# A change to a kernel

A Trainium2 kernel in Tile. Each change is traced through the code before it is run; then its result is given, and at the end why.

## The inputs

The reference program's inputs, by name, type and shape:

~~~text
x: float32 [12500, 64]
src: int32 [412500]
dst: int32 [412500]
edge_weight1: float32 [412500, 1]
L0_gnn_W1: float32 [64, 64]
L0_gnn_b1: float32 [64]
L0_gnn_W2: float32 [64, 64]
L0_gnn_b2: float32 [64]
L1_gnn_eW1: float32 [129, 128]
L1_gnn_eb1: float32 [128]
L1_gnn_eW2: float32 [128, 128]
L1_gnn_eb2: float32 [128]
L1_gnn_nW1: float32 [192, 128]
L1_gnn_nb1: float32 [128]
L1_gnn_nW2: float32 [128, 64]
L1_gnn_nb2: float32 [64]
~~~

## The kernel

This version passes the check below. Parts that the changes do not touch are left out, as marked.

~~~python
from contextlib import ExitStack
import numpy as np
import concourse.bass as bass
import concourse.tile as tile
from concourse import mybir
from concourse._compat import with_exitstack
FT = mybir.dt.float32
BF = mybir.dt.bfloat16
F16 = mybir.dt.float16
F8 = mybir.dt.float8e4
I32 = mybir.dt.int32
AF = mybir.ActivationFunctionType
OP = mybir.AluOpType
AX = mybir.AxisListType
PSUM = bass.MemoryType.PSUM
DRAM = bass.MemoryType.DRAM
NN, NE, C = 12500, 412500, 64
BL = 125
NB = 100
NQ = 25
WC = 35
WE = WC * 128
# ... lines 23 to 30 stand in the diff
GP, GT = 125, 100
class Fast:
    def __init__(self, tc, nc, prm, out, ctx, nq=NQ):
        self.tc, self.nc, self.prm, self.out, self.ctx, self.nq = tc, nc, prm, out, ctx, nq
        self.cst = ctx.enter_context(tc.tile_pool(name="cst", bufs=1))
        self.dram = ctx.enter_context(tc.tile_pool(name="dram", bufs=1, space=DRAM))
    def consts(self):
        nc, cst = self.nc, self.cst
# ... lines 39 to 42 left out
        self.identb = cst.tile([128, 128], BF, name="identb")
        nc.vector.tensor_copy(self.identb, self.ident)
        self.identh = cst.tile([128, 128], F16, name="identh")
        nc.vector.tensor_copy(self.identh, self.ident)
# ... lines 47 to 49 left out
        self.onesb = cst.tile([128, 1], BF, name="onesb")
# ... lines 51 to 54 left out
        self.lower = self.ee.tile([128, 128], F16, name="lower")
        self.upper = self.ee.tile([128, 128], F16, name="upper")
# ... lines 57 to 61 left out
        self.io_b = self.ee.tile([128, NBK, 4], BF, name="io_b")
        io(self.io_b, [[1, NBK], [0, 4]])
        self.io_s = self.ee.tile([128, 128, 4], BF, name="io_s")
        io(self.io_s[:, :, 0:4:2], [[1, 128], [0, 2]])
        io(self.io_s[:, :, 1:4:2], [[-1, 128], [0, 2]], base=127)
        self.io_d = cst.tile([128, 250, 4], BF, name="io_d")
# ... lines 68 to 74 left out
    def windows(self):
        nc, tc, prm = self.nc, self.tc, self.prm
        rows = prm["dst"].rearrange("(p r) -> p r", r=3300)
        with tc.tile_pool(name="win", bufs=1) as wp, tc.tile_pool(name="winp", bufs=1, space=PSUM) as ps:
            rs = wp.tile([125, 1], I32, name="rs")
            nc.sync.dma_start(rs, rows[:, 0:1])
# ... lines 81 to 89 left out
            nc.vector.tensor_reduce(out=cnt, in_=lt, axis=AX.X, op=OP.add)
            nc.vector.tensor_scalar(cnt, cnt, -1.0, 0.0, op0=OP.add, op1=OP.max)
            ci = wp.tile([NB, 1], I32, name="ci")
            nc.vector.tensor_copy(ci, cnt)
            row = wp.tile([NB, 3300], I32, name="row")
            nc.gpsimd.indirect_dma_start(out=row, out_offset=None, in_=rows,
                                         in_offset=bass.IndirectOffsetOnAxis(ap=ci[:, 0:1], axis=0))
# ... lines 97 to 99 left out
            nc.vector.tensor_reduce(out=c2, in_=rf, axis=AX.X, op=OP.add)
# ... lines 101 to 105 left out
            self.r0 = self.ee.tile([1, NB], I32, name="r0i")
            nc.vector.tensor_copy(self.r0, pt)
            self.r1 = self.ee.tile([1, NB], I32, name="r1i")
# ... lines 109 to 115 left out
    def load_windows(self, q):
        nc = self.nc
        si = self.pp.tile([128, 4, WC], I32, name="si", bufs=2)
        di = self.pp.tile([128, 4, WC], I32, name="di", bufs=2)
        for c in range(4):
            db = 4 * q + c
            r = self.offset(self.r0, db)
            nc.sync.dma_start(si[:, c, :], self.prm["src"][bass.ds(r, WE)].rearrange("(p j) -> p j", j=WC))
            self.last = nc.sync.dma_start(di[:, c, :], self.prm["dst"][bass.ds(r, WE)].rearrange("(p j) -> p j", j=WC))
        return si, di
    def edge_fields(self, q, si, di):
        nc, pp = self.nc, self.pp
        V = nc.vector
        f = lambda n, dt=FT: pp.tile([128, WC, 4], dt, name=n, bufs=1)
# ... lines 130 to 132 left out
        V.tensor_tensor(out=e, in0=sf, in1=df, op=OP.is_equal)
# ... lines 134 to 137 left out
        V.scalar_tensor_tensor(e, dl, 122.0, e, op0=OP.is_lt, op1=OP.mult)
        V.tensor_tensor(out=t, in0=self.c_s, in1=sb, op=OP.subtract)
        V.tensor_tensor(out=t, in0=t, in1=e, op=OP.mult)
        V.tensor_tensor(out=sb, in0=sb, in1=t, op=OP.add)
        V.tensor_scalar(t, dl, 0.0, None, op0=OP.is_ge)
        V.scalar_tensor_tensor(t, dl, float(BL), t, op0=OP.is_lt, op1=OP.mult)
        V.scalar_tensor_tensor(sb, sb, 1.0, t, op0=OP.add, op1=OP.mult)
        bk = self.bk_all[:, q]
        V.tensor_scalar(bk, sb, -1.0, None, op0=OP.add)
        fl = pp.tile([128, WC, 2, 4], BF, name="ef_f", bufs=2)
        V.tensor_scalar(fl[:, :, 0, :], sf, 1.0, None, op0=OP.add)
        V.tensor_tensor(out=fl[:, :, 1, :], in0=dl, in1=self.c_d, op=OP.add)
        return bk, fl
    def bucket_onehot(self, bk, j):
        oh = self.pp.tile([128, NBK, 4], BF, name="oh", bufs=4)
# ... lines 153 to 155 left out
    def slot_onehot(self, rk, j):
        ohr = self.pp.tile([128, 128, 4], BF, name="ohr", bufs=3)
        self.nc.vector.tensor_tensor(out=ohr, in0=rk[:, j, :].unsqueeze(1).to_broadcast([128, 128, 4]), in1=self.io_s,
                                     op=OP.is_equal)
        return ohr
    def prep(self, q):
        nc = self.nc
        st = {}
        def fields():
# ... lines 165 to 168 left out
            st["bk"], st["fl"] = self.edge_fields(q, *self.loaded.pop(q))
            st["R"] = self.ps_r.tile([128, NBK * 4], FT, name="R")
# ... lines 171 to 173 left out
        def rank_mm(j):
            nc.tensor.matmul(st["R"], self.lower, st["oh"][j].rearrange("p b c -> p (b c)"), start=(j == 0), stop=False,
                             skip_group_check=True)
        def rank_rest(j):
            nc.tensor.matmul(st["R"], self.upper, st["oh"][j].rearrange("p b c -> p (b c)"), start=False,
                             stop=False, skip_group_check=True)
        def scatter(j):
            v = st["v"].pop(j).rearrange("p f b c -> p (f b) c")
            ohr = st["ohr"].pop(j)
# ... lines 183 to 185 left out
        def step(j):
            rk = self.rk_all[:, q]
# ... lines 188 to 190 left out
            rf = self.pp.tile([128, 4], FT, name="rf", bufs=3)
            nc.vector.tensor_reduce(out=rf, in_=st["R"].rearrange("p (b c) -> p c b", c=4), axis=AX.X, op=OP.max)
# ... lines 193 to 195 left out
            nc.vector.tensor_scalar(rk[:, j, :], rf, -MARK, None, op0=OP.add)
# ... lines 197 to 200 left out
            st["ohr"][j] = self.slot_onehot(rk, j)
            v = self.pp.tile([128, 2, NBK, 4], BF, name="v", bufs=3)
            nc.vector.tensor_tensor(out=v, in0=oh.unsqueeze(1).to_broadcast([128, 2, NBK, 4]),
                                    in1=st["fl"][:, j].unsqueeze(2).to_broadcast([128, 2, NBK, 4]), op=OP.mult)
            st["v"][j] = v
            del st["oh"][j]
        def finish():
            scatter(WC - 1)
            F = self.pp.tile([128, 2, 2, NBK], BF, name="F", bufs=2)
            nc.vector.tensor_copy(F, st["S"].rearrange("p k (f b) -> p k f b", f=2))
            nc.vector.tensor_copy(self.sfield[:, 2 * q:2 * q + 2, :], F[:, :, 0, :])
# ... lines 212 to 217 stand in the diff
        V = nc.vector
        t = self.pp.tile([128, 2, NBK], BF, name="vt", bufs=1)
        V.tensor_scalar(t[:, :, 0:NB], F[:, :, 1, 0:NB], self.slot_lo, None, op0=OP.is_ge)
        V.tensor_scalar(t[:, :, NB:NBK], F[:, :, 1, NB:NBK], 0.5, None, op0=OP.is_ge)
        V.scalar_tensor_tensor(t[:, :, 0:NB], F[:, :, 1, 0:NB], self.slot_hi, t[:, :, 0:NB], op0=OP.is_le, op1=OP.mult,
                               accum_out=self.placed[:, 2 * q:2 * q + 1])
        V.scalar_tensor_tensor(t[:, :, NB:NBK], F[:, :, 1, NB:NBK], 250.5, t[:, :, NB:NBK], op0=OP.is_le, op1=OP.mult,
# ... lines 225 to 236 stand in the diff
        V.tensor_tensor(out=t, in0=a, in1=a, op=OP.mult)
        V.tensor_tensor(out=s, in0=b, in1=b, op=OP.mult)
# ... lines 239 to 244 stand in the diff
        for k in range(2):
# ... lines 246 to 296 stand in the diff
                    s, d = self.ss_b[k], self.sd_b[k]
                    V.tensor_tensor(out=s[:, 0:125, :], in0=self.sfield[:, 2 * q + k, NB:NBK].unsqueeze(1).to_broadcast([128, 125, 2]),
                                    in1=self.io_d[:, 0:125, 0:2], op=OP.is_equal)
                    V.tensor_tensor(out=d[:, 0:250, :], in0=D[:, k, NB:NBK].unsqueeze(1).to_broadcast([128, 250, 2]),
                                    in1=self.io_d[:, :, 0:2], op=OP.is_equal)
                    st["ss"].append(s)
                    st["sd"].append(d)
            return steps
        def blocks(g, between):
            ohs, ohd = st.pop(g)
            m = g // 5
            a = self.a_b[(q * 5 + m) % len(self.a_b)]
            for i in range(4):
# ... lines 310 to 316 stand in the diff
                    nc.tensor.matmul(p[:126, k * 251:(k + 1) * 251], st["ss"][k][:, :, i % 2], st["sd"][k][:, :, i % 2],
                                     start=False, stop=True, skip_group_check=True)
# ... lines 319 to 324 stand in the diff
                V.tensor_copy(t, a[0:125, :, 250:507:256].rearrange("p s k -> p k s"))
                n = q * 5 + m
                V.tensor_reduce(out=self.most[0:125, n:n + 1], in_=t, axis=AX.XY, op=OP.max)
                V.tensor_tensor(out=t[:, 0], in0=t[:, 0], in1=t[:, 1], op=OP.add)
                dv = self.deg_s[:, 20 * m:20 * m + 20]
                V.tensor_tensor(out=dv, in0=dv, in1=t[:, 0], op=OP.add)
        def pass1(g, i):
            if g == 0 and i == 0:
                st["E"] = self.ps_p.tile([128, 512], FT, name="E")
            a = self.a_b[(q * 5 + g // 5) % len(self.a_b)]
            nc.tensor.matmul(st["E"][:, 0:500], self.hp[0:125, 4 * g + i, :],
                             a[0:125, (g % 5) * 4 + i, :].rearrange("p (k n) -> p k n", k=2)[:, :, 0:250],
                             start=(g == 0 and i == 0), stop=(g == NQ - 1 and i == 3))
        def evac():
            st["et"] = self.fp.tile([128, 500], FT, name="et", bufs=1)
            nc.scalar.activation(st["et"], st["E"][:, 0:500], AF.Copy)
            st["rowt"] = self.pp.tile([NB, 512], F8, name="rowt", bufs=2)
            nc.sync.dma_start(st["rowt"], self.a_d[:, 125, q, :])
        def fold1():
            rowt = st["rowt"].rearrange("p (k n) -> p k n", k=2)[:, :, 0:250]
            rc = self.pp.tile([NB, 2, 250], BF, name="rc", bufs=1)
            V.tensor_copy(rc, rowt)
            V.tensor_reduce(out=self.most[0:NB, 5 * NQ + q:5 * NQ + q + 1], in_=rc, axis=AX.XY, op=OP.max)
# ... lines 348 to 356 left out
        steps = []
        for g in range(NQ + LAG):
            def step(g=g):
# ... lines 360 to 362 left out
                near = onehots(g + 1) if g + 1 < NQ else []
                def between(i):
                    if g >= LAG:
                        pass1(g - LAG, i)
                    for f in near[len(near) * i // 4:len(near) * (i + 1) // 4]:
                        f()
                if g < NQ:
# ... lines 370 to 375 left out
            steps.append(step)
        steps.append(evac)
        return steps, fold1
# ... lines 379 to 386 left out
        V = self.nc.vector
        V.tensor_copy(parts[:, :, 0:64], v)
        V.tensor_tensor(out=parts[:, :, 64:128], in0=v, in1=parts[:, :, 0:64], op=OP.subtract)
    def fold_norm(self, et, q, parts):
        V = self.nc.vector
        pm = self.fold(et, self.w_id, "p")
        es = self.fp.tile([125, 4, 64], FT, name="es", bufs=1)
        V.tensor_tensor(out=es, in0=pm, in1=self.inv_d[:, 4 * q:4 * q + 4].unsqueeze(2).to_broadcast([125, 4, 64]), op=OP.mult)
        self.split(es, parts[0:125, 4 * q:4 * q + 4, :])
    def ln_relu(self, pool, x, h, n):
        nc = self.nc
        V = nc.vector
# ... lines 399 to 402 left out
        V.tensor_reduce(out=s, in_=x, axis=AX.X, op=OP.add)
        V.tensor_scalar(s, s, 1.0 / C, None, op0=OP.mult)
        V.tensor_tensor(out=h, in0=x, in1=bc(s), op=OP.subtract)
        nc.scalar.activation(sq, h, AF.Square)
        V.tensor_reduce(out=v, in_=sq, axis=AX.X, op=OP.add)
# ... lines 408 to 410 left out
        V.tensor_tensor(out=h, in0=h, in1=bc(v), op=OP.mult)
        V.tensor_scalar(h, h, 0.0, None, op0=OP.max)
    def alloc(self):
        nc, cst, dram = self.nc, self.cst, self.dram
        V = nc.vector
        self.a_d = dram.tile([NB, 128, NQ, 512], F8, name="a_d")
        self.rows = dram.tile([50, 8, NBK, 128], F16, name="rows")
        self.wrows = dram.tile([50, 2, NBK, 128], F16, name="wrows")
        self.sfield = cst.tile([128, 50, NBK], BF, name="sfield")
        self.placed = cst.tile([128, 2 * NQ], FT, name="placed")
        self.most = cst.tile([128, 6 * NQ], FT, name="most")
# ... lines 422 to 431 left out
        V.tensor_scalar(self.slot_lo, self.slot_lo, 0.5, None, op0=OP.add)
        V.tensor_scalar(self.slot_hi, sl, 127.5 - SW, 125.0, op0=OP.is_ge, op1=OP.mult)
        V.tensor_scalar(self.slot_hi, self.slot_hi, 125.5, None, op0=OP.add)
        self.w_id = cst.tile([128, 64], FT, name="w_id")
        V.tensor_tensor(out=self.w_id, in0=self.ident[:, 0:64], in1=self.ident[:, 64:128], op=OP.add)
    def phase1(self):
        nc, tc = self.nc, self.tc
        V = nc.vector
# ... lines 440 to 444 left out
                nc.scalar.dma_start(x, xv[:, 20 * m:20 * m + 20, :])
                self.ln_relu(xp, x, h, 20)
                V.tensor_scalar(h, h, H0S, None, op0=OP.mult)
                self.split(h, self.hp[0:125, 20 * m:20 * m + 20, :])
        self.dfield = {}
        with tc.tile_pool(name="pp", bufs=2) as self.pp, tc.tile_pool(name="fp", bufs=2) as self.fp, \
                tc.tile_pool(name="psr", bufs=1, space=PSUM) as self.ps_r, tc.tile_pool(name="pss", bufs=1, space=PSUM) as self.ps_s, \
# ... lines 452 to 466 stand in the diff
            for t in self.a_b:
                nc.gpsimd.memset(t.rearrange("p a b -> p (a b)").bitcast(BF), 0.0)
            builds, tail, made = [], None, 0
            done = 0
            for q in range(self.nq):
                for n, f in enumerate(self.prep(q)):
                    f()
# ... lines 474 to 476 left out
                    while builds and done < now:
                        builds.pop(0)()
# ... lines 479 to 487 left out
    def pow2(self, t):
        i = t.bitcast(I32)
        self.nc.vector.tensor_tensor(out=i, in0=i, in1=self.expmask[:t.shape[0], 0:1], op=OP.bitwise_and)
    def scales(self):
        nc, tc, cst, prm = self.nc, self.tc, self.cst, self.prm
        V = nc.vector
        self.expmask = cst.tile([128, 1], I32, name="expmask")
# ... lines 495 to 497 left out
        with tc.tile_pool(name="scl", bufs=1) as wp, tc.tile_pool(name="sclp", bufs=1, space=PSUM) as ps:
            def load(name, ap, shape):
                t = wp.tile(shape, FT, name="sc_" + name)
# ... lines 501 to 505 left out
            def colsum(t, rows):
                p = ps.tile([128, 4], FT, name="sc_p", bufs=2)
                n = t.shape[1]
                nc.tensor.matmul(p[:n, 0:1], t, self.onesf[:rows, 0:1], start=True, stop=True)
                return p[:n, 0:1]
            def allmax(t):
                n = t.shape[0]
# ... lines 513 to 515 left out
                V.tensor_reduce(out=m, in_=p[:, :n], axis=AX.X, op=OP.max)
                return m
            def to_scale(b, s, inv):
                n = b.shape[0]
# ... lines 520 to 524 left out
            w1 = absol(load("w1", prm["W1"], [64, 64]))
            b1 = absol(load("b1", col(prm["b1"]), [64, 1]))
            t = wp.tile([64, 1], FT, name="sc_a")
            V.scalar_tensor_tensor(t, colsum(w1, 64), 8.0, b1, op0=OP.mult, op1=OP.add)
            self.sc1, self.isc1 = C1("sc1"), C1("isc1")
            to_scale(allmax(t), self.sc1, self.isc1)
            ws = absol(load("ws", prm["eW1"][0:64, :], [64, 128]))
            wd = absol(load("wd", prm["eW1"][64:128, :], [64, 128]))
            cc = absol(load("cc", prm["eW1"][128:129, :].rearrange("o n -> n o"), [128, 1]))
            eb = absol(load("eb", col(prm["eb1"]), [128, 1]))
# ... lines 535 to 540 left out
            V.tensor_reduce(out=wm, in_=wv, axis=AX.X, op=OP.max, apply_absolute_value=True)
# ... lines 542 to 554 left out
            w2 = absol(load("w2", prm["eW2"], [128, 128]))
            eb2 = absol(load("eb2", col(prm["eb2"]), [128, 1]))
            V.tensor_scalar(bd, colsum(w2, 128), e1[:, 0:1], None, op0=OP.mult)
            V.tensor_tensor(out=bd, in0=bd, in1=eb2, op=OP.add)
            self.sc2, self.isc2 = C1("sc2"), C1("isc2")
            to_scale(allmax(bd), self.sc2, self.isc2)
            self.dist = self.ee.tile([48, 2, 500], F16, name="dist")
            V.tensor_copy(self.dist, load("dist", prm["dist"], [48, 2, 500]))
# ... lines 563 to 566 left out
    def load_w(self, q):
        wt = self.qp.tile([128, 4, WC], FT, name="wt", bufs=2)
        for c in range(4):
            db = 4 * q + c
            r = self.offset(self.r1, db)
            self.last = self.nc.sync.dma_start(wt[:, c, :], self.prm["w"][bass.ds(r, WE), :].rearrange("(p j) o -> p (j o)", j=WC))
        return wt
    def weights(self, q):
        nc = self.nc
        V = nc.vector
        self.pp = self.qp
        st = {}
        def begin():
# ... lines 580 to 583 left out
            w = self.wl.pop(q).rearrange("p c j -> p j c")
            parts = self.qp.tile([128, WC, 2, 4], F16, name="wparts", bufs=2)
# ... lines 586 to 591 left out
        def step(j):
            oh = self.bucket_onehot(self.bk_all[:, q], j)
            ohr = self.slot_onehot(self.rk_all[:, q], j)
            v = self.qp.tile([128, 2, NBK, 4], F16, name="wv", bufs=3)
# ... lines 596 to 600 left out
        def finish():
            wo = self.qp.tile([NBK, 2, 2, 128], F16, name="wo", bufs=2)
            F = self.qp.tile([128, 2, 2, NBK], F16, name="wF", bufs=2)
            V.tensor_copy(F, st["S"])
            for k in range(2):
                for f in range(2):
                    p = self.ps_t.tile([128, 128], F16, name="wp")
                    nc.tensor.transpose(p[:NBK, :], F[:, k, f, :], self.identh)
# ... lines 609 to 611 left out
    def pass_t(self, parts, finish):
        nc = self.nc
        NP = 10
        bf = self.a_d.rearrange("b s q c -> (b s) (q c)").bitcast(BF)
        pend = None
        for g in range(NQ):
            E = self.ps_a.tile([128, 512], FT, name="E")
            for m in range(50 // NP):
                t = self.qp.tile([128, NP, 512], BF, name="slab", bufs=5)
                nc.sync.dma_start_transpose(t, bf[512 * g:512 * g + 512, 128 * NP * m:128 * NP * (m + 1)])
                tv = t.bitcast(F8).rearrange("p k (i s r) -> p k r i s", i=4, r=2)
# ... lines 623 to 633 left out
    def pass_a(self, parts, finish):
# ... lines 635 to 637 left out
        for q0 in range(0, NQ, QG):
            qs = range(q0, min(q0 + QG, NQ))
            E = {q: self.ps_a.tile([128, 512], FT, name="E") for q in qs}
            for m in range(NB // NS):
                t = self.qp.tile([128, NS, QG, 512], F8, name="slab", bufs=5)
# ... lines 643 to 655 left out
            def evac(q, E):
                et = self.fp.tile([128, 500], FT, name="et", bufs=4)
                if q % 2:
                    nc.scalar.activation(et, E[:, 0:500], AF.Copy)
# ... lines 660 to 662 left out
            for q in qs:
                et = evac(q, E[q])
                pend.append(lambda q=q, et=et: finish(et, q))
        for f in pend:
            f()
    def tick(self, n=1):
        for _ in range(n):
            if self.todo:
                self.todo.pop(0)()
# ... lines 672 to 675 left out
    def passes(self):
        nc, tc = self.nc, self.tc
        V = nc.vector
        w1s, w2s = (self.cst.tile([128, 64], FT, name=n) for n in ("w1s", "w2s"))
        for t, n in ((w1s, "W1"), (w2s, "W2")):
            nc.scalar.dma_start(t[0:64, :], self.prm[n])
            nc.scalar.dma_start(t[64:128, :], self.prm[n])
        b1, b2 = self.row_bc("b1r", self.prm["b1"], 64), self.row_bc("b2r", self.prm["b2"], 64)
        V.tensor_scalar(b1, b1, self.sc1[:, 0:1], None, op0=OP.mult)
# ... lines 685 to 687 left out
        with tc.tile_pool(name="qp", bufs=2) as self.qp, tc.tile_pool(name="fp2", bufs=2) as self.fp, \
# ... lines 689 to 691 left out
            def node_t(E, g, w, dinv, b):
                et = self.fp.tile([128, 500], FT, name="et", bufs=4)
                nc.scalar.activation(et, E[:, 0:500], AF.Copy)
# ... lines 695 to 699 left out
            def fin2(E, g):
                t = node_t(E, g, w1s, d1, b1)
                V.tensor_scalar(t, t, 0.0, None, op0=OP.max)
                self.split(t, self.hp[0:125, 4 * g:4 * g + 4, :])
            def fin4(E, g):
                t = node_t(E, g, w2s, d2, b2)
# ... lines 706 to 712 left out
    def layer1(self):
        nc, tc, prm, cst = self.nc, self.tc, self.prm, self.cst
        V = nc.vector
        with tc.tile_pool(name="l1", bufs=2) as lp, tc.tile_pool(name="l1p", bufs=2, space=PSUM) as ps, \
                tc.tile_pool(name="l1g", bufs=1, space=PSUM) as pg, tc.tile_pool(name="l1m", bufs=2, space=PSUM) as pm:
            one = lambda n, shape, dt=FT: lp.tile(shape, dt, name=n, bufs=1)
            ws = one("ws", [64, 128])
            wd = one("wd", [65, 128])
            nc.scalar.dma_start(ws, prm["eW1"][0:64, :])
            nc.scalar.dma_start(wd[0:64, :], prm["eW1"][64:128, :])
            nc.scalar.dma_start(wd[64:65, :], prm["eb1"].rearrange("(o n) -> o n", o=1))
# ... lines 724 to 726 left out
            nc.scalar.dma_start(cr, prm["eW1"][128:129, :])
            V.tensor_tensor(out=cr, in0=cr, in1=self.scrow[:1, :], op=OP.mult)
            V.tensor_scalar(cr, cr, self.iscw[0:1, 0:1], None, op0=OP.mult)
            cp = one("cp", [1, 2, 4, 128], F16)
            V.tensor_copy(cp[:, 0], cr.unsqueeze(1).to_broadcast([1, 4, 128]))
            V.tensor_tensor(out=cp[:, 1], in0=cr.unsqueeze(1).to_broadcast([1, 4, 128]), in1=cp[:, 0], op=OP.subtract)
            P_b = [one(f"P{i}", [128, 2, 4, 128], F16) for i in range(2)]
# ... lines 734 to 737 left out
            nc.scalar.dma_start(w2, prm["eW2"])
            eb2 = self.row_bc("eb2r", prm["eb2"], 128)
            nb2 = self.row_bc("nb2r", prm["nb2"], 64)
            nwa, nwh, nw2, nb1 = one("nwa", [128, 128]), one("nwh", [64, 128]), one("nw2", [128, 64]), one("nb1", [128, 1])
            nc.scalar.dma_start(nwh, prm["nW1"][0:64, :])
            nc.scalar.dma_start(nwa, prm["nW1"][64:192, :])
            nc.scalar.dma_start(nw2, prm["nW2"])
            nc.scalar.dma_start(nb1, prm["nb1"].rearrange("(n o) -> n o", o=1))
# ... lines 746 to 748 left out
            Q = one("Q", [125, NB, 2, 128], F16)
# ... lines 750 to 753 left out
            def transposed(g, dst):
                p = pm.tile([128, 4, 128], FT, name="pm")
                for i in range(4):
                    nc.tensor.matmul(p[:64, i, 0:125], self.h[:, 4 * g + i, :], self.ident[:125, :125], start=True, stop=True,
                                     is_transpose=True, skip_group_check=True)
                nc.scalar.activation(dst[0:64], p[:64, :, 0:125], AF.Copy)
            def make_q(n):
# ... lines 761 to 766 left out
                nc.scalar.activation(q[:, :, 0, :], p[:125], AF.Copy)
# ... lines 768 to 773 left out
            def make_p(g):
# ... lines 775 to 779 left out
                nc.scalar.activation(P[0:125, 0], p[:125], AF.Copy)
                V.tensor_tensor(out=P[0:125, 1], in0=p[:125], in1=P[0:125, 0], op=OP.subtract)
            NBT = 5
            batches = [(g, b) for g in range(NQ) for b in range(50 // NBT + 1)]
            rowv = self.rows.rearrange("k f b s -> f k b s")
            wrowv = self.wrows.rearrange("k f b s -> f k b s")
            ld, oh = {}, {}
            def load(n):
                g, b = batches[n]
                dr = lp.tile([125, NBT, 512], F16, name="dr", bufs=2)
                st = lp.tile([127, NBT, 512], F16, name="oht", bufs=3)
                bc = lambda a: a.unsqueeze(0).to_broadcast([125] + list(a.shape))
                if b < 50 // NBT:
                    k = slice(NBT * b, NBT * b + NBT)
                    cols = slice(4 * g, 4 * g + 4)
# ... lines 795 to 797 left out
                else:
                    k = slice(2 * g, 2 * g + 2)
                    cols = slice(NB, NBK)
# ... lines 801 to 893 left out
            def node(g):
                a = aq.pop(g)[:125].rearrange("p b (r f) -> p b r f", r=2)
                ag = lp.tile([125, 4, 128], FT, name="ag", bufs=1)
                nc.scalar.activation(ag, a[:, :, 0, :], AF.Copy)
                V.tensor_tensor(out=ag, in0=a[:, :, 1, :], in1=ag, op=OP.add)
                ht = hts.pop(g)
                st = {}
                def turn():
                    p = pm.tile([128, 4, 128], FT, name="pm")
                    for i in range(4):
                        nc.tensor.matmul(p[:, i, 0:125], ag[:, i, :], self.ident[:125, :125], start=True, stop=True,
                                         is_transpose=True, skip_group_check=True)
                    st["at"] = lp.tile([128, 4, 125], FT, name="at", bufs=1)
                    nc.scalar.activation(st["at"], p[:, :, 0:125], AF.Copy, scale=self.isc2)
                def hidden():
# ... lines 909 to 913 left out
                    nc.scalar.activation(st["z"], pv, AF.Silu, bias=nb1)
                def result():
# ... lines 916 to 921 left out
                    V.tensor_tensor(out=o, in0=o, in1=nb2[:125].unsqueeze(1).to_broadcast([125, 4, 64]), op=OP.add)
                    nc.sync.dma_start(outv[:, 4 * g:4 * g + 4, :], o)
                late.extend([None, turn, None, hidden, None, result])
# ... lines 925 to 935 left out
            for t in range(nt + L3):
                if t < nt:
# ... lines 938 to 945 left out
                    if g == 0 and b < 50 // NBT:
                        pr = NBT * b + k
                        if pr % 2 == 0 and pr // 2 + 1 < NQ:
                            make_q(pr // 2 + 1)
                    if b == 8 and k == 0 and g + 1 < NQ:
                        turn_h(g + 1)
                    if b == 8 and k == 3 and g + 1 < NQ:
                        make_p(g + 1)
                    front(t)
                    if todo:
                        todo.pop(0)()
                if 0 <= t - L2 < nt:
                    second(t - L2)
                f = late.pop(0) if late else None
# ... lines 960 to 966 left out
    def verdict(self):
        nc = self.nc
        V = nc.vector
        self.flag = self.cst.tile([1, 1], I32, name="flag")
        with self.tc.tile_pool(name="vd", bufs=1) as vp, self.tc.tile_pool(name="vdp", bufs=1, space=PSUM) as ps:
            a = vp.tile([128, 2], FT, name="vd_a")
            V.tensor_reduce(out=a[:, 0:1], in_=self.placed, axis=AX.X, op=OP.add)
            V.tensor_reduce(out=a[:, 1:2], in_=self.most, axis=AX.X, op=OP.max)
# ... lines 975 to 978 left out
            V.tensor_reduce(out=b[:, 0:1], in_=p[:, 128:256], axis=AX.X, op=OP.max)
# ... lines 980 to 982 left out
    def run(self):
# ... lines 984 to 986 left out
        with tc.tile_pool(name="hh", bufs=1) as hh:
            self.h = hh.tile([125, NB, C], FT, name="h")
            self.hp = self.h.rearrange("p b c -> p (b c)").bitcast(F16).rearrange("p (b c) -> p b c", b=NB)
            with tc.tile_pool(name="ee", bufs=1) as ee:
# ... lines 991 to 995 left out
                self.ep = ee.tile([125, NB, 128], F16, name="ep")
                self.bk_all = ee.tile([128, NQ, WC, 4], BF, name="bk_all")
                self.rk_all = ee.tile([128, NQ, WC, 4], BF, name="rk_all")
# ... lines 999 to 1005 left out
def general_path(tc, nc, prm, out):
    NJ, NI = 33, 100
    with tc.tile_pool(name="g_dram", bufs=1, space=DRAM) as dram, tc.tile_pool(name="g_cst", bufs=1) as cst:
# ... lines 1009 to 1020 left out
        def const(name, ap, shape):
            t = cst.tile(shape, FT, name="g_" + name)
# ... lines 1023 to 1025 left out
        w1 = const("w1", prm["W1"], [64, 64])
        w2 = const("w2", prm["W2"], [64, 64])
        b1 = const("b1", row(prm["b1"]), [1, 64])
        b2 = const("b2", row(prm["b2"]), [1, 64])
        ew1 = const("ew1", prm["eW1"][0:128, :], [128, 128])
        ew1c = cst.tile([2, 128], FT, name="g_ew1c")
        nc.sync.dma_start(ew1c[0:1, :], prm["eW1"][128:129, :])
        nc.sync.dma_start(ew1c[1:2, :], row(prm["eb1"]))
        ew2 = const("ew2", prm["eW2"], [128, 128])
        eb2 = const("eb2", row(prm["eb2"]), [1, 128])
        nw1h = const("nw1h", prm["nW1"][0:64, :], [64, 128])
        nw1a = const("nw1a", prm["nW1"][64:192, :], [128, 128])
        nb1 = const("nb1", prm["nb1"].rearrange("(n o) -> n o", o=1), [128, 1])
        nw2 = const("nw2", prm["nW2"], [128, 64])
        nb2 = const("nb2", row(prm["nb2"]), [1, 64])
        src_v = prm["src"].rearrange("(i p j) -> p i j", p=GP, j=NJ)
        dst_v = prm["dst"].rearrange("(i p j) -> p i j", p=GP, j=NJ)
# ... lines 1043 to 1048 left out
        def ln_relu(pool, x, h):
# ... lines 1050 to 1052 left out
            nc.vector.tensor_reduce(out=s, in_=x, axis=AX.X, op=OP.add)
# ... lines 1054 to 1056 left out
            nc.vector.tensor_reduce(out=v, in_=sq, axis=AX.X, op=OP.add)
# ... lines 1058 to 1062 left out
        def linear(pool, ps, xin, w, xout, width=64):
            for t in range(GT):
# ... lines 1065 to 1070 left out
                nc.scalar.activation(xout[:, t, 0:64], p2, AF.Copy)
# ... lines 1072 to 1077 left out
        def chunk_ids(wp, it):
            ids = {}
            for nm, v in (("s", src_v), ("d", dst_v)):
                t = wp.tile([GP, NJ], I32, name="g_i" + nm)
                nc.sync.dma_start(t, v[:, bass.ds(it, 1), :].rearrange("p i j -> p (i j)"))
# ... lines 1083 to 1092 left out
        def gather(t, table, idx, width):
            nc.gpsimd.indirect_dma_start(out=t, out_offset=None, in_=table,
                                         in_offset=bass.IndirectOffsetOnAxis(ap=idx, axis=0))
        def add_rows(wp, ps, table, ki, kf, j, rows, width):
            sel = selector(wp, ps, kf, j)
            pa = ps.tile([GP, width], FT, name="g_pa")
            nc.tensor.matmul(pa, sel, rows, start=True, stop=True)
# ... lines 1100 to 1102 left out
            nc.gpsimd.indirect_dma_start(out=table, out_offset=bass.IndirectOffsetOnAxis(ap=ki[:, j:j + 1], axis=0),
                                         in_=old, in_offset=None)
# ... lines 1105 to 1138 left out
        with tc.tile_pool(name="g_n2", bufs=1) as pool, tc.tile_pool(name="g_ps2", bufs=2, space=PSUM) as ps:
# ... lines 1140 to 1143 left out
            sb = bias_bc(pool, ps, b1)
# ... lines 1145 to 1153 left out
        with tc.tile_pool(name="g_n3", bufs=1) as pool, tc.tile_pool(name="g_ps3", bufs=2, space=PSUM) as ps:
# ... lines 1155 to 1160 left out
            sb = bias_bc(pool, ps, b2)
# ... lines 1162 to 1168 left out
        with tc.tile_pool(name="g_l1", bufs=3) as wp, tc.tile_pool(name="g_l1p", bufs=1, space=PSUM) as ps:
            with tc.For_i(0, NI, 1) as it:
# ... lines 1171 to 1173 left out
                nc.sync.dma_start(wt, w_v[:, bass.ds(it, 1), :].rearrange("p i j -> p (i j)"))
                nc.vector.memset(wo, 1.0)
                nc.vector.tensor_copy(wo[:, :, 0], wt)
                for j in range(NJ):
# ... lines 1178 to 1199 left out
                    nc.tensor.matmul(pf, ones[:, :GP], eb2, start=False, stop=True)
# ... lines 1201 to 1203 left out
        with tc.tile_pool(name="g_n4", bufs=1) as pool, tc.tile_pool(name="g_ps4", bufs=1, space=PSUM) as ps:
# ... lines 1205 to 1211 left out
            for t in range(GT):
# ... lines 1213 to 1223 left out
                z = pool.tile([128, GP], FT, name="g_zz", bufs=3)
                nc.scalar.activation(z, pz, AF.Silu, bias=nb1)
                po = ps.tile([GP, 64], FT, name="g_q4")
                nc.tensor.matmul(po, z, nw2, start=True, stop=False)
                nc.tensor.matmul(po, ones[:, :GP], nb2, start=False, stop=True)
                nc.vector.tensor_tensor(out=ov[:, t, :], in0=po, in1=xv[:, t, :], op=OP.add)
            nc.sync.dma_start(pt(out), ov)
@with_exitstack
# ... lines 1232 to 1239 stand in the diff
def _distance_rows():
    t = np.zeros((48, 2, 500), np.float32)
    for base, half, first, count, width in ((0, 0, 0, 4, 125), (32, 0, 0, 2, 250), (32, 1, 2, 2, 250)):
        v = np.arange(1, width + 1)
        a, b = v // 16, v % 16
        for r, row in enumerate((np.ones(width), -2 * a, -2 * b, a * a + b * b)):
# ... lines 1246 to 1251 stand in the diff
    nc = _bacc.Bacc("TRN2", target_bir_lowering=False, num_devices=1)
    arrays, args = {}, []
    for name in _INS:
# ... lines 1255 to 1263 stand in the diff
        kernel_body(tc, *args)
    r = _run(nc, [arrays], core_ids=[0])
    return r.results[0]["out_0"]
~~~

## The check

Each version is built for the chip and then run in the instruction-level simulator with its race detector on. The run must end, and the outputs must be finite and agree with the reference within bounds. A version can fail by a data race, a semaphore race, a deadlock, NaN or inf, wrong values, a read of memory that it has not written, or a refusal by the build. The simulator fills memory that was never written with NaN and refuses most reads of bytes that still belong to an earlier tile. Tile gives a tile its slot at its first write; tiles of one tag take their slots in the order in which the code first writes them, while other ready work may be reordered; a deadlock over slots is found when the kernel is built. The race detector takes semaphore waits and drains, with what follows from them, as order. Queue order serves between TensorE's matmuls and transposes, except in the row-tile case below; on another engine it does not order a compute instruction's write after an earlier compute instruction's read, whatever the distance. It also counts as data races, when nothing orders them, two engines on one PSUM bank and 32-partition quadrant, reads included; two matmuls from different row tiles of one tiling mode into one bank and quadrant; and two Pool instructions in which different Q7 cores both read or both write the same 16 partitions, the cores being counted from each operand's start partition. A wait on an engine's compute instruction covers its earlier compute instructions. Most reads of SBUF or PSUM bytes last written under another tensor's name are refused, padding included.

## Change 1, to the kernel above

~~~diff
--- before.py
+++ after.py
@@ -23,8 +23,13 @@
 NBK = 102
 SW = 76
 BEHIND = 12
-GH = 13
-ACT_D = {g for g in range(NQ) if g % 5 in (1, 3)}
+NEAR = (1, 3, 4)
+NR = 5 * len(NEAR)
+RH = (NR + 1) // 2
+HOT = [g for g in range(NQ) if g % 5 not in NEAR]
+ACT_D = {(g, k) for g in range(NQ) for k in range(2) if g % 5 in (1, 3) and (g + k) % 4 != 3}
+HB = 3
+HW = 384
 MARK = 2048.0
 MAGIC = 12582912.0
 H0S = 4096.0
@@ -212,6 +217,7 @@
             self.dfield[q % 2] = F[:, :, 1, :]
             self.slots_out(q, F)
             self.digits(q, F)
+            self.hot_rows(q, F)
         return [fields] + [lambda j=j: step(j) for j in range(WC)] + [finish]
     def slots_out(self, q, F):
         nc = self.nc
@@ -225,12 +231,13 @@
                                accum_out=self.placed[:, 2 * q + 1:2 * q + 2])
     def digits(self, q, F):
         V = self.nc.vector
-        K = self.pp.tile([128, 2, 2, 4, NB], F16, name="K", bufs=1)
-        u = self.pp.tile([128, 4, NB], FT, name="ku", bufs=1)
+        K = self.pp.tile([128, 2, 2, 4, 4 * NR], F16, name="K", bufs=1)
+        u = self.pp.tile([128, 4, 4 * NR], FT, name="ku", bufs=1)
         t, a, b, s = (K[:, :, :, i, :].rearrange("p k f n -> p (k f) n") for i in range(4))
-        w = self.pp.tile([128, 4, NB], F16, name="kw", bufs=1)
-        V.tensor_copy(w.rearrange("p n (i g) -> p n i g", i=4),
-                      F[:, :, :, 0:NB].rearrange("p k f (g i) -> p (k f) i g", i=4))
+        w = self.pp.tile([128, 4, 4 * NR], F16, name="kw", bufs=1)
+        for n, r in enumerate(NEAR):
+            V.tensor_copy(w.rearrange("p n (i m r) -> p n i m r", i=4, m=5)[:, :, :, :, n],
+                          F[:, :, :, 0:NB].rearrange("p k f (m r i) -> p (k f) i m r", r=5, i=4)[:, :, :, :, r])
         V.tensor_scalar(u, w, 1.0 / 16, 1.0 / 32 - 0.5, op0=OP.mult, op1=OP.add)
         V.tensor_scalar(a, u, MAGIC, -MAGIC, op0=OP.add, op1=OP.add)
         V.scalar_tensor_tensor(b, a, -16.0, w, op0=OP.mult, op1=OP.add)
@@ -239,6 +246,24 @@
         V.tensor_tensor(out=t, in0=t, in1=s, op=OP.add)
         self.F = F
         self.K = K
+    def hot_rows(self, q, F):
+        V = self.nc.vector
+        u = self.pp.tile([128, 2, NB], FT, name="hu", bufs=1)
+        i = self.pp.tile([128, 2, NB], I32, name="hi", bufs=2)
+        V.scalar_tensor_tensor(u, F[:, :, 1, 0:NB], 126.0, F[:, :, 0, 0:NB], op0=OP.mult, op1=OP.add)
+        V.tensor_scalar(i, u, 126.0 * 251 - 1, 0.0, op0=OP.min, op1=OP.max)
+        self.hot_todo += [(q, g, i) for g in HOT]
+        self.gather_hot()
+    def gather_hot(self):
+        while self.hot_todo and len(self.hot) < HB:
+            q, g, i = self.hot_todo.pop(0)
+            t = self.pp.tile([128, 2, 4, HW], F8, name="hot", bufs=HB)
+            for k in range(2):
+                for n in range(4):
+                    self.nc.gpsimd.indirect_dma_start(
+                        out=t[:, k, n, :], out_offset=None, in_=self.prm["hot"],
+                        in_offset=bass.IndirectOffsetOnAxis(ap=i[:, k, 4 * g + n:4 * g + n + 1], axis=0))
+            self.hot[q, g] = t
     def rows_out(self, q):
         nc = self.nc
         K = self.K
@@ -246,51 +271,58 @@
             p = self.ps_m.tile([128, 8, 128], F16, name="pm")
             for f in range(2):
                 for n in range(3):
-                    nc.tensor.matmul(p[:NB, 3 * f + n, :], K[:, k, f, n, :], self.identh, start=True, stop=True, is_transpose=True,
+                    nc.tensor.matmul(p[:4 * NR, 3 * f + n, :], K[:, k, f, n, :], self.identh, start=True, stop=True, is_transpose=True,
                                      skip_group_check=True)
                 nc.tensor.matmul(p[:NBK, 6 + f, :].bitcast(BF), self.F[:, k, f, :], self.identb, start=True, stop=True,
                                  is_transpose=True, skip_group_check=True)
             rt = self.pp.tile([NBK, 8, 128], F16, name="rt", bufs=1)
-            nc.scalar.activation(rt[0:NB, 0:6, :], p[:NB, 0:6, :], AF.Copy)
+            nc.scalar.activation(rt[0:4 * NR, 0:6, :], p[:4 * NR, 0:6, :], AF.Copy)
             nc.scalar.activation(rt[:, 6:8, :], p[:NBK, 6:8, :].bitcast(BF), AF.Copy)
             rv = self.rows[2 * q + k].rearrange("f b s -> b f s")
-            nc.sync.dma_start(rv[0:NB, 0:6, :], rt[0:NB, 0:6, :])
+            nc.sync.dma_start(rv[0:4 * NR, 0:6, :], rt[0:4 * NR, 0:6, :])
             nc.sync.dma_start(rv[:, 6:8, :], rt[:, 6:8, :])
         for h in range(2):
             R = self.rk_b[(2 * q + h) % 3]
-            g0, g1 = GH * h, min(GH * (h + 1), NQ)
+            g0, g1 = RH * h, min(RH * (h + 1), NR)
             for f in range(2):
                 for r in range(3):
                     nc.sync.dma_start(R[32 * f + 4 * r:32 * f + 4 * r + 4, :, 0:g1 - g0, :],
-                                      self.rows[2 * q:2 * q + 2, 3 * f + r, 0:NB, :].rearrange("k (i g) s -> i k g s", i=4)[:, :, g0:g1, :])
+                                      self.rows[2 * q:2 * q + 2, 3 * f + r, 0:4 * NR, :].rearrange("k (i g) s -> i k g s", i=4)[:, :, g0:g1, :])
     def build(self, q, tail):
         nc = self.nc
         V = nc.vector
         st = {}
         def onehots(g):
             D = self.dfield[q % 2]
-            R = self.rk_b[(2 * q + g // GH) % 3]
+            x = g // 5 * len(NEAR) + NEAR.index(g % 5) if g not in HOT else 0
+            R = self.rk_b[(2 * q + x // RH) % 3]
             ohs, ohd = [], []
             st[g] = (ohs, ohd)
             steps = []
+            if g in HOT:
+                t = self.hot[q, g]
+                for k in range(2):
+                    ohs.append(lambda i, k=k: t[:, k, i, 0:126])
+                    ohd.append(lambda i, k=k: t[:, k, i, 126:377])
             def near(n, k, rows, half, o):
                 def f():
                     p = self.ps_m.tile([128, 512], FT, name="pm")
-                    nc.tensor.matmul(p[:, 0:500], R[rows, k, g % GH, :], self.dist[rows, half, :], start=True, stop=True)
-                    nc.scalar.activation(o.rearrange("p n i -> p i n"), p[:, 0:500].rearrange("p (i n) -> p i n", i=n), AF.Relu,
-                                         scale=-1.0, bias=1.0)
+                    nc.tensor.matmul(p[:, 0:500], R[rows, k, x % RH, :], self.dist[rows, half, :], start=True, stop=True)
+                    nc.scalar.activation(o, p[:, 0:500].rearrange("p (i n) -> p i n", i=n), AF.Relu,
+                                         scale=-1.0, bias=1.0, **({"saturate": False} if n == 4 else {}))
                 return f
-            for k in range(2):
-                n = (2 * (q * NQ + g) + k) % len(self.ohs_b)
+            for k in range(2 if g not in HOT else 0):
+                n = self.turn % len(self.ohs_b)
+                self.turn += 1
                 s, d = self.ohs_b[n], self.ohd_b[n]
-                steps.append(near(4, k, slice(0, 16), 0, s[:, 0:125, :]))
-                if g in ACT_D:
-                    steps += [near(2, k, slice(32, 48), h, d[:, 0:250, 2 * h:2 * h + 2]) for h in range(2)]
+                steps.append(near(4, k, slice(0, 16), 0, s[:, :, 0:125]))
+                if (g, k) in ACT_D:
+                    steps += [near(2, k, slice(32, 48), h, d[:, 0:250, 2 * h:2 * h + 2].rearrange("p n i -> p i n")) for h in range(2)]
                 else:
                     V.tensor_tensor(out=d[:, 0:250, :], in0=D[:, k, 4 * g:4 * g + 4].unsqueeze(1).to_broadcast([128, 250, 4]),
                                     in1=self.io_d, op=OP.is_equal)
-                ohs.append(s)
-                ohd.append(d)
+                ohs.append(lambda i, s=s: s[:, i, :])
+                ohd.append(lambda i, d=d: d[:, :, i])
             if g == q:
                 st["ss"], st["sd"] = [], []
                 for k in range(2):
@@ -310,7 +342,7 @@
                 p = self.ps_e.tile([128, 512], FT, name="pe")
                 mine = g == q
                 for k in range(2):
-                    nc.tensor.matmul(p[:126, k * 251:(k + 1) * 251], ohs[k][:, :, i], ohd[k][:, :, i], start=(k == 0),
+                    nc.tensor.matmul(p[:126, k * 251:(k + 1) * 251], ohs[k](i), ohd[k](i), start=(k == 0),
                                      stop=not (mine and k == i // 2), skip_group_check=True)
                 if mine:
                     k = i // 2
@@ -319,6 +351,9 @@
                 nc.scalar.activation(a[0:126, (g % 5) * 4 + i, :].rearrange("p (k n) -> p k n", k=2)[:, :, 0:251],
                                      p[:126, 0:502].rearrange("p (k n) -> p k n", k=2), AF.Copy, saturate=True)
                 between(i)
+            if g in HOT:
+                del self.hot[q, g]
+                self.gather_hot()
             if g % 5 == 4:
                 nc.sync.dma_start(self.a_d[20 * m:20 * m + 20, :, q, :].rearrange("b s c -> s b c"), a)
                 t = self.pp.tile([125, 2, 20], FT, name="dt", bufs=2)
@@ -452,15 +487,18 @@
                 tc.tile_pool(name="pse", bufs=3, space=PSUM) as self.ps_e, tc.tile_pool(name="psp", bufs=1, space=PSUM) as self.ps_p, \
                 tc.tile_pool(name="psm", bufs=2, space=PSUM) as self.ps_m:
             pp = self.pp
-            self.ohs_b = [pp.tile([128, 126, 4], BF, name=f"ohs{i}", bufs=1) for i in range(4)]
+            self.turn, self.hot, self.hot_todo = 0, {}, []
+            self.ohs_b = [pp.tile([128, 4, 126], F8, name=f"ohs{i}", bufs=1) for i in range(4)]
             self.ohd_b = [pp.tile([128, 251, 4], BF, name=f"ohd{i}", bufs=1) for i in range(4)]
             self.ss_b = [pp.tile([128, 126, 2], BF, name=f"ss{i}", bufs=1) for i in range(2)]
             self.sd_b = [pp.tile([128, 251, 2], BF, name=f"sd{i}", bufs=1) for i in range(2)]
             self.a_b = [pp.tile([128, 20, 512], F8, name=f"ab{i}", bufs=1) for i in range(2)]
-            self.rk_b = [pp.tile([48, 2, GH, 128], F16, name=f"rk{i}", bufs=1) for i in range(3)]
+            self.rk_b = [pp.tile([48, 2, RH, 128], F16, name=f"rk{i}", bufs=1) for i in range(3)]
             for t in self.rk_b:
                 nc.gpsimd.memset(t, 1.0)
-            for t in self.ohs_b + self.ss_b:
+            for t in self.ohs_b:
+                nc.gpsimd.memset(t[:, :, 125:126], 1.0)
+            for t in self.ss_b:
                 nc.gpsimd.memset(t[:, 125:126, :], 1.0)
             for t in self.ohd_b + self.sd_b:
                 nc.gpsimd.memset(t[:, 250:251, :], 1.0)
@@ -1232,8 +1270,9 @@
 def kernel_body(ctx, tc, *aps):
     nc = tc.nc
     prm = dict(zip(_SHORT, aps))
+    prm["hot"] = prm["hot"].bitcast(F8)
     Fast(tc, nc, prm, aps[-1], ctx).run()
-_SHORT = ['x', 'src', 'dst', 'w', 'W1', 'b1', 'W2', 'b2', 'eW1', 'eb1', 'eW2', 'eb2', 'nW1', 'nb1', 'nW2', 'nb2', 'dist']
+_SHORT = ['x', 'src', 'dst', 'w', 'W1', 'b1', 'W2', 'b2', 'eW1', 'eb1', 'eW2', 'eb2', 'nW1', 'nb1', 'nW2', 'nb2', 'dist', 'hot']
 _INS = ['x', 'src', 'dst', 'edge_weight1', 'L0_gnn_W1', 'L0_gnn_b1', 'L0_gnn_W2', 'L0_gnn_b2', 'L1_gnn_eW1',
         'L1_gnn_eb1', 'L1_gnn_eW2', 'L1_gnn_eb2', 'L1_gnn_nW1', 'L1_gnn_nb1', 'L1_gnn_nW2', 'L1_gnn_nb2']
 _OUTS = [((NN, C), 'float32')]
@@ -1246,6 +1285,17 @@
             for i in range(count):
                 t[base + 4 * r + first + i, half, i * width:(i + 1) * width] = row
     return t
+def _hot_rows():
+    d, s = np.arange(251), np.arange(126)
+    t = np.zeros((251, 126, HW), np.uint8)
+    for v in d[1:]:
+        t[v, :, 126 + v - 1] = 1
+    for v in s[1:]:
+        t[:, v, v - 1] = 1
+    t[:, :, 125] = t[:, :, 376] = 1
+    return (t * np.uint8(0x38)).reshape(251 * 126, HW)
+def _constants():
+    return {"dist": _distance_rows(), "hot": _hot_rows()}
 def kernel(**inputs):
     import concourse.bacc as _bacc
     from concourse.bass_utils import run_bass_kernel_spmd as _run
@@ -1255,9 +1305,9 @@
         a = np.ascontiguousarray(inputs[name])
         arrays[f"in_{name}"] = a
         args.append(nc.dram_tensor(f"in_{name}", a.shape, mybir.dt.from_np(a.dtype), kind="ExternalInput").ap())
-    dist = _distance_rows()
-    arrays["in_dist"] = dist
-    args.append(nc.dram_tensor("in_dist", dist.shape, FT, kind="ExternalInput").ap())
+    for name, a in _constants().items():
+        arrays[f"in_{name}"] = a
+        args.append(nc.dram_tensor(f"in_{name}", a.shape, mybir.dt.from_np(a.dtype), kind="ExternalInput").ap())
     for i, (shape, dtype) in enumerate(_OUTS):
         args.append(nc.dram_tensor(f"out_{i}", shape, mybir.dt.from_np(np.dtype(dtype)), kind="ExternalOutput").ap())
     with tile.TileContext(nc) as tc:
~~~

### Trace

1. Hunks in order.
   - Constants: NEAR=(1,3,4), NR=15, RH=8, HOT = g with g%5 in (0,2), ten per q. ACT_D becomes (g,k) pairs; HB=3, HW=384; GH goes.
   - `finish` adds `hot_rows`.
   - `digits` shrinks K, ku and kw from 100 to 60 columns and reorders them.
   - `hot_rows`/`gather_hot` are new: tags `hu` (1), `hi` (2), `hot` (3), and indirect DMAs on the Pool queue.
   - `rows_out` moves 60 rows in planes 0:6; `rk_b` halves are cut at RH.
   - `onehots` builds only NEAR blocks; HOT blocks read the gathered tile. Buffers are picked by `self.turn`; `ohs_b` becomes F8 [128,4,126].
   - `blocks` calls lambdas, deletes hot entries and gathers more.
   - Setup memsets change; the host adds table `hot` and its argument.

2. Digit layout. `w` is viewed as (i m r) with i=4, m=5, r=3, 60 in all. The source is (m r i), r=5, i=4: column 20m+4r+i, which is block g=5m+r, sub-block i. After indexing, both sides are [128,4,4,5] with three free dims. The copies for n=0,1,2 cover all 60 columns. Destination column is 15i+3m+n. `rows_out` reads back `(i g)` with i=4, so g=3m+n, which equals `x = g // 5 * len(NEAR) + NEAR.index(g % 5)`. First: g=1, x=0. Middle: g=13, x=7. Last: g=24, x=14. Consistent.

3. Halves. h=0 carries x 0..7, h=1 carries x 8..14 (g0,g1 = 8,15), seven of eight columns. Readers use `x // RH` and `x % RH`: x=14 gives half 1, column 6, written. Question: does `rows_out(q+1)` overwrite `rk_b[(2q+3)%3]`, the buffer of q's first half, before build q has issued its reads? The old half 0 ended at g=12, prepared in step 11. The new one ends at g=13, prepared in step 12, so one step later. The call of `rows_out` and the use of BEHIND are in left-out lines. If BEHIND=12 counts build steps still to go out of about 26 plus LAG, then at least 14 are done and step 12 is past. If it counts steps done, step 12 would be too late. The printed lines do not decide this; it stays as a residual risk.

4. Are rows of planes 0:6 beyond 60 read later? The reload takes `0:4 * NR`. In layer 1 the row view loads are left out, but the `NB:NBK` columns exist only in planes 6:8, and those are still written for all 102 rows. `rt[0:60,0:6]` is written before its DMA. No printed reader touches an unwritten row.

5. Transposes. Output is `p[:60]` for planes 0..5 and `p[:102]` for 6,7, all contracting over 128 partitions, so there are no different row tiles. 128 two-byte elements start aligned and in even runs, as the PSUM page of the Trainium skill wants of a 2-byte transpose. ACT reads exactly the written parts.

6. Hot index. `u = 126*d + s`; F is BF with d at most 250 and s at most 125, exact. The maximum is 126*250+125=31625, which is the table's last row (126*251-1). The cast to I32 is of an exact integer. The table is `(251, 126, HW)` reshaped with d major, so they agree. Row (d,s) has ones at s-1, 126+d-1, 125 and 376. Slice 0:126 is the source one-hot plus the constant; 126:377 is 251 wide, with the constant at 376-126=250. An empty slot (0,0) gives only the constants, as the equality with 1..250 and relu(1-dist²) gave. Byte 0x38 is exponent 7, mantissa 0: 1.0 in e4m3. Values match.

7. Indirect DMA. Destination is [128,384], source F8 rows of 384, offset a [128,1] int32 column: the form of the `row` gather. No cast, since `prm["hot"]` is bitcast to F8 before use. It is issued from Pool, as the DMA page requires for indirect. All 384 bytes of each (k,n), eight gathers, fill the tile before a matmul reads it.

8. Slots of `hot`. At finish(0): g=0,2,5 gathered, len 3. In `step`, `onehots(g + 1)` precedes block g. Block 0 ends: delete, gather 7. Block 2: gather 10. Block 5: gather 12. Looking up g=7 at step 6 finds it present. After block 17, only 20,22 of q remain plus any of q+1. Could q+1's entries be queued ahead of q's? `hot_todo` is FIFO, so no. If finish(q+1) comes after some deletions, `gather_hot` refills there. The fourth tile takes a slot whose matmul readers are all traced earlier, so no cycle appears: the gather waits for PE, and PE's older matmuls wait only for older gathers.

9. `hi`, two slots. The tile for q+2 is first written in finish(q+2). Its slot needs q's gathers, all traced by the end of build q. With builds in order and a lag below one q, they precede it. If one build lagged two preps, `dfield[q % 2]` would break likewise. No deadlock shows.

10. `turn`. Near blocks take two buffers each: g=1 uses 0,1; g=3 uses 2,3; g=4 uses 0,1; g=6 uses 2,3. At step 3 the DVE write of d for g=4 goes to buffers 0,1, last read by block 1; block 3 reads 2,3. Lambdas bind s and d by default argument; hot ones bind k, and `t` is local to each call. Values are preserved.

11. ACT output. `o` is `s[:, :, 0:125]` [128,4,125] from (i n) of 500; for d, [128,2,250] through the rearranged view. Values are 0 or 1, so `saturate=False` loses nothing. Column 125 of `ohs_b` comes from its memset of `t[:, :, 125:126]`, never overwritten. Each operand byte has a writer.

12. Matmul dtypes. Near: F8 stationary with BF moving; hot: F8 with F8. `pass1` already pairs F16 with F8, so a mixed pair without fp32 builds. The extra `mine` matmul in BF adds to the same bank with start=False; products are fp32 in PSUM.

13. Empty `near` for hot g: slices of an empty list do nothing. With g==q hot (q=0) the `ss`/`sd` code still runs.

14. Space per partition. Added: hot 9216, hu 800, hi 1600, sum 11616. Removed: rk 7680, ohs about 1984, K 1280, ku 640, kw 320, sum about 11904. Growth is negative.

15. Host. Argument order is dist, hot, then out; `_SHORT` has 18 names and `aps[-1]` is still out. `_constants` keeps that order.

16. Weighing. The riskiest new access is the gathered tile under three slots, closed by the FIFO in `gather_hot` and the deletion after each block's matmuls. The open point is the later end of half 0 in step 3; three rotating buffers and a lag near half a build make harm less likely. The forecast is that the version passes.

Verdict before the run: it passes the check (chance of passing: 75 in 100).

### Result

The version passed the check.

## Why change 1 passed

A near version was refused by the build:

~~~text
ValueError: Not enough space for pool "pp" with 93.40625 kb per partition, max_allocated=0 in MemoryType.SB. There was 92.65625 kb per partition left
  Pool allocated at kernel.py:481
  line 1310, in kernel: kernel_body(tc, *args)
~~~

From that version to this one (the hunks that bear on the fault; 2 others are left out):

~~~diff
--- before.py
+++ after.py
@@ -24,6 +24,8 @@
 SW = 76
 BEHIND = 12
-GH = 13
-HOT = {g for g in range(NQ) if g % 5 in (0, 2)}
+NEAR = (1, 3, 4)
+NR = 5 * len(NEAR)
+RH = (NR + 1) // 2
+HOT = [g for g in range(NQ) if g % 5 not in NEAR]
 ACT_D = {(g, k) for g in range(NQ) for k in range(2) if g % 5 in (1, 3) and (g + k) % 4 != 3}
 HB = 3
@@ -230,10 +232,11 @@
     def digits(self, q, F):
         V = self.nc.vector
-        K = self.pp.tile([128, 2, 2, 4, NB], F16, name="K", bufs=1)
-        u = self.pp.tile([128, 4, NB], FT, name="ku", bufs=1)
+        K = self.pp.tile([128, 2, 2, 4, 4 * NR], F16, name="K", bufs=1)
+        u = self.pp.tile([128, 4, 4 * NR], FT, name="ku", bufs=1)
         t, a, b, s = (K[:, :, :, i, :].rearrange("p k f n -> p (k f) n") for i in range(4))
-        w = self.pp.tile([128, 4, NB], F16, name="kw", bufs=1)
-        V.tensor_copy(w.rearrange("p n (i g) -> p n i g", i=4),
-                      F[:, :, :, 0:NB].rearrange("p k f (g i) -> p (k f) i g", i=4))
+        w = self.pp.tile([128, 4, 4 * NR], F16, name="kw", bufs=1)
+        for n, r in enumerate(NEAR):
+            V.tensor_copy(w.rearrange("p n (i m r) -> p n i m r", i=4, m=5)[:, :, :, :, n],
+                          F[:, :, :, 0:NB].rearrange("p k f (m r i) -> p (k f) i m r", r=5, i=4)[:, :, :, :, r])
         V.tensor_scalar(u, w, 1.0 / 16, 1.0 / 32 - 0.5, op0=OP.mult, op1=OP.add)
         V.tensor_scalar(a, u, MAGIC, -MAGIC, op0=OP.add, op1=OP.add)
@@ -269,21 +272,21 @@
             for f in range(2):
                 for n in range(3):
-                    nc.tensor.matmul(p[:NB, 3 * f + n, :], K[:, k, f, n, :], self.identh, start=True, stop=True, is_transpose=True,
+                    nc.tensor.matmul(p[:4 * NR, 3 * f + n, :], K[:, k, f, n, :], self.identh, start=True, stop=True, is_transpose=True,
                                      skip_group_check=True)
                 nc.tensor.matmul(p[:NBK, 6 + f, :].bitcast(BF), self.F[:, k, f, :], self.identb, start=True, stop=True,
                                  is_transpose=True, skip_group_check=True)
             rt = self.pp.tile([NBK, 8, 128], F16, name="rt", bufs=1)
-            nc.scalar.activation(rt[0:NB, 0:6, :], p[:NB, 0:6, :], AF.Copy)
+            nc.scalar.activation(rt[0:4 * NR, 0:6, :], p[:4 * NR, 0:6, :], AF.Copy)
             nc.scalar.activation(rt[:, 6:8, :], p[:NBK, 6:8, :].bitcast(BF), AF.Copy)
             rv = self.rows[2 * q + k].rearrange("f b s -> b f s")
-            nc.sync.dma_start(rv[0:NB, 0:6, :], rt[0:NB, 0:6, :])
+            nc.sync.dma_start(rv[0:4 * NR, 0:6, :], rt[0:4 * NR, 0:6, :])
             nc.sync.dma_start(rv[:, 6:8, :], rt[:, 6:8, :])
         for h in range(2):
             R = self.rk_b[(2 * q + h) % 3]
-            g0, g1 = GH * h, min(GH * (h + 1), NQ)
+            g0, g1 = RH * h, min(RH * (h + 1), NR)
             for f in range(2):
                 for r in range(3):
                     nc.sync.dma_start(R[32 * f + 4 * r:32 * f + 4 * r + 4, :, 0:g1 - g0, :],
-                                      self.rows[2 * q:2 * q + 2, 3 * f + r, 0:NB, :].rearrange("k (i g) s -> i k g s", i=4)[:, :, g0:g1, :])
+                                      self.rows[2 * q:2 * q + 2, 3 * f + r, 0:4 * NR, :].rearrange("k (i g) s -> i k g s", i=4)[:, :, g0:g1, :])
     def build(self, q, tail):
         nc = self.nc
@@ -292,5 +295,6 @@
         def onehots(g):
             D = self.dfield[q % 2]
-            R = self.rk_b[(2 * q + g // GH) % 3]
+            x = g // 5 * len(NEAR) + NEAR.index(g % 5) if g not in HOT else 0
+            R = self.rk_b[(2 * q + x // RH) % 3]
             ohs, ohd = [], []
             st[g] = (ohs, ohd)
@@ -490,5 +494,5 @@
             self.sd_b = [pp.tile([128, 251, 2], BF, name=f"sd{i}", bufs=1) for i in range(2)]
             self.a_b = [pp.tile([128, 20, 512], F8, name=f"ab{i}", bufs=1) for i in range(2)]
-            self.rk_b = [pp.tile([48, 2, GH, 128], F16, name=f"rk{i}", bufs=1) for i in range(3)]
+            self.rk_b = [pp.tile([48, 2, RH, 128], F16, name=f"rk{i}", bufs=1) for i in range(3)]
             for t in self.rk_b:
                 nc.gpsimd.memset(t, 1.0)
~~~

The place that could most easily break is the space of pool "pp". The new `hot` tag costs 3 × 3072 = 9216 bytes per partition, `hu` 800 and `hi` 1600. The near version kept 100 digit columns and `GH = 13`, and the build refused it: 93.40625 kb wanted, 92.65625 left, a shortfall of 768 bytes.

The passing version prepares digit rows only for the 15 blocks that are not gathered. The three `rk_b` tiles, declared `[48, 2, RH, 128]` with RH 8, fall from 6656 to 4096 bytes each and save 7680. `K` falls from 3200 to 1920, `ku` from 1600 to 960 and `kw` from 800 to 480, saving 2240. The total is 9920 bytes, 9.6875 KiB, so the pool needs about 83.72 KiB. The deciding rule, that a pool must fit in what is left, comes from the message; the sizes come from the code.

The smaller tiles stay right because writer and reader agree. `digits` puts block g at 3m+n, `rows_out` cuts at `RH * h`, and `onehots` uses `x = g // 5 * len(NEAR) + NEAR.index(g % 5)` with `x // RH`.

The trace in hindsight. The forecast was right. Step 14 decided the space question and steps 2 and 3 the indexing. Step 14 is false in two figures. "ohs about 1984": four tiles go from 1008 to 504 bytes, padded to 1024 and 512, which saves 2048. "sum about 11904": 7680 + 2048 + 1280 + 640 + 320 = 11968. Against 11616 added, the growth is still negative, so its conclusion holds.

Step 3 left the reuse of `rk_b` open because the use of BEHIND is left out, and step 9 assumed how far builds lag. The pass settles both for the checker in this run, as it does the slot order of `hot` in step 8. Nothing was run on a chip.

To carry over. When a change adds multi-buffered tiles to a nearly full SBUF pool, add the new tags against the shrunken ones in bytes. Where a packed index makes the shrinking possible, check that its writer and reader use the same mapping.
